# A change to a kernel

A Trainium2 kernel in raw Bass. Each change is traced through the code before it is run; then its result is given, and at the end why.

## The inputs

From the reference program:

~~~python
kernel_name = 'mk_seq_postln_d1_jaxref_r4_d13f98'
_drawn_inputs = setup_inputs
def setup_inputs(seed: int=0):
    np.random.seed(seed)
    _w = jnp.asarray
    def _L0_attn_setup():
        import jax, jax.numpy as jnp
        import numpy as np
        NUM_HEADS = 32
        EPS = 1e-15
        key = jax.random.key(seed)
        k1, k2, k3, k4 = jax.random.split(key, 4)
        B, N, C = (8, 1024, 256)
        x = jax.random.normal(k1, (B, N, C), dtype=jnp.float32)
        qkv_weight = jax.random.normal(k2, (3 * C, C), dtype=jnp.float32) * C ** (-0.5)
        proj_weight = jax.random.normal(k3, (C, C), dtype=jnp.float32) * C ** (-0.5)
        proj_bias = jax.random.normal(k4, (C,), dtype=jnp.float32) * 0.01
        return {'x': x, 'qkv_weight': qkv_weight, 'proj_weight': proj_weight, 'proj_bias': proj_bias}
    _L0_attn_in = _L0_attn_setup()
    def _L0_ffn_setup():
        import jax, jax.numpy as jnp
        import numpy as np
        DIM = 256
        HIDDEN = 768
        SCALE = 1.0 / 127.0
        def _dequant(w_int, dtype):
            return w_int.astype(dtype) * jnp.asarray(SCALE, dtype)
        key = jax.random.key(seed)
        k_x, k_g, k_u, k_d = jax.random.split(key, 4)
        x = jax.random.normal(k_x, (4, 512, DIM), dtype=jnp.float32)
        w_gate = jax.random.randint(k_g, (HIDDEN, DIM), -127, 128, dtype=jnp.int32)
        w_up = jax.random.randint(k_u, (HIDDEN, DIM), -127, 128, dtype=jnp.int32)
        w_down = jax.random.randint(k_d, (DIM, HIDDEN), -127, 128, dtype=jnp.int32)
        return {'x': x, 'w_gate': w_gate, 'w_up': w_up, 'w_down': w_down}
    _L0_ffn_in = _L0_ffn_setup()
    _d = {'L0_attn_x': _L0_attn_in['x'], 'L0_attn_qkv_weight': _L0_attn_in['qkv_weight'], 'L0_attn_proj_weight': _L0_attn_in['proj_weight'], 'L0_attn_proj_bias': _L0_attn_in['proj_bias'], 'L0_ffn_w_gate': _L0_ffn_in['w_gate'], 'L0_ffn_w_up': _L0_ffn_in['w_up'], 'L0_ffn_w_down': _L0_ffn_in['w_down']}
    _x0 = _d['L0_attn_x']
    _d['L0_attn_x'] = jax.random.normal(jax.random.fold_in(jax.random.key(seed), 1), (16, 512, 256), dtype=_x0.dtype)
    del _x0
    return _d
def setup_inputs(seed=0):
    import zlib
    import numpy as np
    out = dict(_drawn_inputs(seed))
    spreads = {}
    factors = {'L0_attn_proj_bias': 4.639}
    for name, (base, spread) in spreads.items():
        noise = np.random.default_rng([zlib.crc32(name.encode()), seed]).standard_normal(out[name].shape)
        drawn = base * np.exp(spread * noise) if base else spread * noise
        out[name] = jnp.asarray(drawn.astype(out[name].dtype))
    for name, factor in factors.items():
        out[name] = (out[name] * factor).astype(out[name].dtype)
    return out
~~~

## The kernel

This version passes the check below.

~~~python
from contextlib import ExitStack
import numpy as np
import concourse.bass as bass
from concourse import mybir
FP32 = mybir.dt.float32
FP32R = mybir.dt.float32r
INT32 = mybir.dt.int32
ALU = mybir.AluOpType
ACT = mybir.ActivationFunctionType
AX = mybir.AxisListType
P = 128
NB, TB = 16, 512
C = 256
HEADS, HD = 32, 8
HID = 768
KC = C // P
HH = HEADS // KC
NT = TB // P
NH = HID // P
BANK = 512
VW = P + 2
NW = P + HH
DEN_EPS = 1e-15
LN_EPS = 1e-5
WSCALE = float(np.float32(1.0 / 127.0))
class Stage:
    def __init__(self, sem, step=1):
        self.sem, self.step = sem, step
    def done(self, instruction):
        return instruction.then_inc(self.sem, self.step)
    def wait(self, engine, b):
        if not isinstance(b, int) or b >= 0:
            engine.wait_ge(self.sem, (b + 1) * self.step)
def build(nc, x, xT, q_w, kv_w, proj_w, bias, gate_w, up_w, down_w, shape_consts, out):
    ctx = ExitStack()
    with ctx:
        def sb(name, shape, dt=FP32):
            return ctx.enter_context(nc.sbuf_tensor(name, shape, dt))
        def stage(name, step=1):
            return Stage(ctx.enter_context(nc.semaphore(name)), step)
        def stages(name, n):
            return [stage(f"{name}{k}") for k in range(n)]
        consts = sb("consts", [P, 2 * P + HH])
        ident = consts[:, 0:P]
        hblock = consts[:, P:2 * P]
        hcol = consts[:, 2 * P:]
        bias_sb = sb("bias_sb", [P, C])
        ones_col = sb("ones_col", [P, 1])
        wq_raw, wkv_raw = sb("wq_raw", [P, KC, C]), sb("wkv_raw", [P, KC, 2 * C])
        wp_raw = sb("wp_raw", [P, KC, C])
        wg_raw = sb("wg_raw", [P, KC, HID], INT32)
        wu_raw = sb("wu_raw", [P, KC, HID], INT32)
        wd_raw = sb("wd_raw", [P, NH, C], INT32)
        wq_hi, wq_lo = sb("wq_hi", [P, KC, C], FP32R), sb("wq_lo", [P, KC, C], FP32R)
        wkv_hi, wkv_lo = sb("wkv_hi", [P, KC, 2 * C], FP32R), sb("wkv_lo", [P, KC, 2 * C], FP32R)
        wp_hi, wp_lo = sb("wp_hi", [P, KC, C], FP32R), sb("wp_lo", [P, KC, C], FP32R)
        wg_hi, wg_lo = sb("wg_hi", [P, KC, HID], FP32R), sb("wg_lo", [P, KC, HID], FP32R)
        wu_hi, wu_lo = sb("wu_hi", [P, KC, HID], FP32R), sb("wu_lo", [P, KC, HID], FP32R)
        wd_hi, wd_lo = sb("wd_hi", [P, NH, C], FP32R), sb("wd_lo", [P, NH, C], FP32R)
        lo_squares = sb("lo_squares", [P, 3])
        lo_flag = sb("lo_flag", [1, 1])
        xT_raw = sb("xT_raw", [P, KC, TB])
        xT_hi, xT_lo = sb("xT_hi", [P, KC, TB], FP32R), sb("xT_lo", [P, KC, TB], FP32R)
        x_raw = sb("x_raw", [P, NT * C])
        xb = sb("xb", [P, NT * C])
        qT, qT_first = sb("qT", [P, KC, TB]), sb("qT_first", [P, KC, TB])
        kv = sb("kv", [P, NT, 2 * KC, VW])
        vk = sb("vk", [P, KC, NW])
        den = sb("den", [P, NT, HEADS])
        rden = sb("rden", [P, NT, HEADS])
        att = sb("att", [P, NT, C])
        attT_hi, attT_lo = sb("attT_hi", [P, KC, TB], FP32R), sb("attT_lo", [P, KC, TB], FP32R)
        r1 = sb("r1", [P, NT, C])
        st1, mv1 = sb("st1", [P, NT, 6]), sb("mv1", [P, NT, 2])
        ve1, rstd1 = sb("ve1", [P, NT]), sb("rstd1", [P, NT])
        x1, x1_last = sb("x1", [P, NT, C]), sb("x1_last", [P, NT, C])
        x1T_hi, x1T_lo = sb("x1T_hi", [P, KC, TB], FP32R), sb("x1T_lo", [P, KC, TB], FP32R)
        silu = sb("silu", [P, 2, TB])
        h = sb("h", [P, NH, TB])
        lo_junk = h[:].rearrange("p j t -> p (j t)")[:, 0:KC * HID]
        h_hi, h_lo = sb("h_hi", [P, NH, TB], FP32R), sb("h_lo", [P, NH, TB], FP32R)
        r2 = sb("r2", [P, NT, C])
        st2, mv2 = sb("st2", [P, NT, 6]), sb("mv2", [P, NT, 2])
        ve2, rstd2 = sb("ve2", [P, NT]), sb("rstd2", [P, NT])
        out_sb, out_last = sb("out_sb", [P, NT, C]), sb("out_last", [P, NT, C])
        minus_half, ln_eps = sb("minus_half", [P, NT]), sb("ln_eps", [P, NT])
        gate_ps = [ctx.enter_context(nc.psum_tensor(f"gate_ps{n}", [P, BANK], FP32)) for n in range(2)]
        up_ps = [ctx.enter_context(nc.psum_tensor(f"up_ps{n}", [P, BANK], FP32)) for n in range(2)]
        abcd = ctx.enter_context(nc.psum_tensor("abcd_ps", [P, 4, BANK], FP32))
        A, B, CC, D = (abcd[:, n, :] for n in range(4))
        num_ps = abcd[:, :, 0:KC * NW].rearrange("p t (k n) -> p t k n", k=KC)
        wq_in, wkv_in, wp_in, wg_in, wu_in, wd_in = (stage(f"{n}_in", 16) for n in ("wq", "wkv", "wp", "wg", "wu", "wd"))
        consts_in, bias_in = stage("consts_in", 16), stage("bias_in", 16)
        wq_hi_ok, wq_lo_ok, wkv_hi_ok, wkv_lo_ok = (stage(f"{n}_ok") for n in ("wq_hi", "wq_lo", "wkv_hi", "wkv_lo"))
        w_hi_ok, wp_lo_ok, ffn_lo_ok = stage("w_hi_ok"), stage("wp_lo_ok"), stages("ffn_lo_ok", 3)
        squares_ok, flag_mm, flag_ok = stages("squares_ok", 3), stage("flag_mm"), stage("flag_ok")
        ones_ok, pool_consts_ok = stage("ones_ok"), stage("pool_consts_ok")
        xT_in, x_in, stored = stage("xT_in", 16), stage("x_in", 16), stage("stored", 16)
        xT_hi_ok, xT_lo_ok, xb_ok = stage("xT_hi_ok"), stage("xT_lo_ok"), stage("xb_ok")
        q_mm, q_ok = stages("q_mm", KC), stages("q_ok", KC)
        kv_mm, kv_ok = stages("kv_mm", NT), stages("kv_ok", NT)
        vk_mm, ksum_ok, vk_ok = stage("vk_mm"), stage("ksum_ok"), stage("vk_ok")
        num_mm, den_ok, rden_ok, att_ok = stage("num_mm"), stage("den_ok"), stage("rden_ok"), stage("att_ok")
        attT_mm, attT_hi_ok, attT_lo_ok = stages("attT_mm", KC), stages("attT_hi_ok", KC), stages("attT_lo_ok", KC)
        proj_mm, r1_ok = stages("proj_mm", 2), stages("r1_ok", 2)
        st1_ok, mv1_ok, ve1_ok, rstd1_ok, x1_ok = (stage(f"{n}_ok") for n in ("st1", "mv1", "ve1", "rstd1", "x1"))
        x1T_mm, x1T_hi_ok, x1T_lo_ok = stages("x1T_mm", KC), stages("x1T_hi_ok", KC), stages("x1T_lo_ok", KC)
        gate_mm, up_mm = stages("gate_mm", NH), stages("up_mm", NH)
        silu_ok, h_ok = stages("silu_ok", NH), stages("h_ok", NH)
        h_hi_ok, h_lo_ok = stages("h_hi_ok", NH), stages("h_lo_ok", NH)
        down_mm, r2_ok = stages("down_mm", 2), stages("r2_ok", 2)
        st2_ok, mv2_ok, ve2_ok, rstd2_ok, out_ok = (stage(f"{n}_ok") for n in ("st2", "mv2", "ve2", "rstd2", "out"))
        st2_pair, mv2_pair, ve2_pair = stages("st2_pair", 2), stages("mv2_pair", 2), stages("ve2_pair", 2)
        rstd2_pair, out_pair = stages("rstd2_pair", 2), stages("out_pair", 2)
        def f32(tile):
            return tile.bitcast(FP32)
        block = ctx.enter_context(nc.Block())
        @block.sync
        def _(sp):
            def load_xT(b):
                xT_lo_ok.wait(sp, b - 1)
                xT_in.done(sp.dma_start(xT_raw[:], xT[b]))
            def step(n):
                any_n = not isinstance(n, int)
                if any_n or n + 1 < NB:
                    load_xT(n + 1)
                if any_n or n >= 2:
                    out_ok.wait(sp, n - 2)
                    stored.done(sp.dma_start(out[n - 2], out_sb[:].rearrange("p t c -> p (t c)")))
                    stored.wait(sp, n - 2)
                if any_n or n < NB:
                    xb_ok.wait(sp, n - 1)
                    x_in.done(sp.dma_start(x_raw[:], x[n]))
            load_xT(0)
            wq_in.done(sp.dma_start(wq_raw[:], q_w))
            wkv_in.done(sp.dma_start(wkv_raw[:], kv_w))
            consts_in.done(sp.dma_start(consts[:], shape_consts))
            x_in.done(sp.dma_start(x_raw[:], x[0]))
            bias_in.done(sp.dma_start(bias_sb[:], bias.partition_broadcast(P)))
            wp_in.done(sp.dma_start(wp_raw[:], proj_w))
            load_xT(1)
            wg_in.done(sp.dma_start(wg_raw[:], gate_w))
            wu_in.done(sp.dma_start(wu_raw[:], up_w))
            wd_in.done(sp.dma_start(wd_raw[:], down_w))
            step(1)
            with sp.Fori(2, NB - 1) as n:
                step(n)
            step(NB - 1)
            step(NB)
            for n in range(2):
                out_pair[n].wait(sp, 0)
                halves = slice(n * 2 * C, (n + 1) * 2 * C)
                stored.done(sp.dma_start(out[NB - 1][:, halves],
                                         out_last[:, 2 * n:2 * n + 2, :].rearrange("p t c -> p (t c)")))
            sp.wait_ge(stored.sem, 16 * (NB + 1))
        @block.gpsimd
        def _(pool):
            nc.gpsimd.memset(ln_eps[:], LN_EPS)
            pool_consts_ok.done(nc.gpsimd.memset(minus_half[:], -0.5))
            def rstd(b, mv, mv_ok, ve, ve_ok, rs, rs_ok, tiles=slice(0, NT)):
                mv_ok.wait(pool, b)
                ve_ok.done(nc.gpsimd.tensor_tensor(ve[:, tiles], mv[:, tiles, 1], ln_eps[:, tiles], ALU.add))
                ve_ok.wait(pool, b)
                rs_ok.done(nc.gpsimd.tensor_tensor(rs[:, tiles], ve[:, tiles], minus_half[:, tiles], ALU.pow))
            def rstd_1(b):
                rstd(b, mv1, mv1_ok, ve1, ve1_ok, rstd1, rstd1_ok)
            def rstd_2(b):
                rstd(b, mv2, mv2_ok, ve2, ve2_ok, rstd2, rstd2_ok)
            def xT_lo_of(b):
                xT_hi_ok.wait(pool, b)
                xT_lo_ok.done(nc.gpsimd.tensor_tensor(xT_lo[:], xT_raw[:], f32(xT_hi[:]), ALU.subtract))
            def xb_of(b):
                x_in.wait(pool, b)
                r1_ok[1].wait(pool, b - 1)
                xb_ok.done(nc.gpsimd.tensor_tensor(
                    xb[:].rearrange("p (t c) -> p t c", t=NT), x_raw[:].rearrange("p (t c) -> p t c", t=NT),
                    bias_sb[:].unsqueeze(1).to_broadcast([P, NT, C]), ALU.add))
            wq_hi_ok.wait(pool, 0)
            wq_lo_ok.done(nc.gpsimd.tensor_tensor(wq_lo[:], wq_raw[:], f32(wq_hi[:]), ALU.subtract))
            pool_consts_ok.wait(pool, 0)
            bias_in.wait(pool, 0)
            xb_of(0)
            rstd_1(0)
            with pool.Fori(1, NB - 1) as i:
                xT_lo_of(i + 1)
                xb_of(i)
                rstd_1(i)
                rstd_2(i - 1)
            xb_of(NB - 1)
            rstd_1(NB - 1)
            rstd_2(NB - 2)
            for n in range(2):
                rstd(0, mv2, mv2_pair[n], ve2, ve2_pair[n], rstd2, rstd2_pair[n], slice(2 * n, 2 * n + 2))
        @block.scalar
        def _(act):
            def relu(dst, src, ok):
                ok.done(nc.scalar.activation(dst, src, ACT.Relu))
            def rounded(dst, src, ok):
                ok.done(nc.scalar.activation(dst, src, ACT.Copy))
            def silu_of(b, *blocks):
                for j in blocks:
                    gate_mm[j].wait(act, b)
                    silu_ok[j].done(nc.scalar.activation(silu[:, j % 2, :], gate_ps[j % 2][:], ACT.Silu, scale=WSCALE))
            def h_hi_of(b, *blocks):
                for j in blocks:
                    h_ok[j].wait(act, b)
                    rounded(h_hi[:, j, :], h[:, j, :], h_hi_ok[j])
            def xT_hi_of(b):
                xT_in.wait(act, b)
                kv_mm[NT - 1].wait(act, b - 1)
                rounded(xT_hi[:], xT_raw[:], xT_hi_ok)
            def q_relu(b, banks=(CC, D), dst=qT):
                for k in range(KC):
                    q_mm[k].wait(act, b)
                    relu(dst[:, k, :], banks[k], q_ok[k])
            def kv_relu(t, b, bank):
                kv_mm[t].wait(act, b)
                relu(kv[:, t, :, 0:P], bank.rearrange("p (n c) -> p n c", c=P), kv_ok[t])
            def T_hi_of(b, T_mm, T_hi, T_hi_ok, banks):
                for k in range(KC):
                    T_mm[k].wait(act, b)
                    rounded(T_hi[:, k, :], banks[k], T_hi_ok[k])
            def attT_hi_of(b):
                T_hi_of(b, attT_mm, attT_hi, attT_hi_ok, (A, B))
            def x1T_hi_of(b, banks=(CC, D)):
                T_hi_of(b, x1T_mm, x1T_hi, x1T_hi_ok, banks)
            nc.scalar.preload_act_table(ACT.Silu)
            wq_in.wait(act, 0)
            rounded(wq_hi[:], wq_raw[:], wq_hi_ok)
            wkv_in.wait(act, 0)
            rounded(wkv_hi[:], wkv_raw[:], wkv_hi_ok)
            q_relu(0, dst=qT_first)
            for t in range(NT):
                kv_relu(t, 0, (A, B)[t % 2])
            xT_hi_of(1)
            q_relu(1, (gate_ps[0][:], gate_ps[1][:]))
            kv_relu(0, 1, up_ps[0][:])
            kv_relu(1, 1, up_ps[1][:])
            attT_hi_of(0)
            kv_relu(2, 1, gate_ps[0][:])
            kv_relu(3, 1, gate_ps[1][:])
            for n, lo in enumerate((wg_lo, wu_lo, wd_lo)):
                ffn_lo_ok[n].wait(act, 0)
                if n:
                    squares_ok[n - 1].wait(act, 0)
                squares_ok[n].done(nc.scalar.activation(
                    lo_junk, f32(lo[:]).rearrange("p a b -> p (a b)"), ACT.Square, accum_out=lo_squares[:, n:n + 1]))
            x1T_hi_of(0, (gate_ps[1][:], up_ps[1][:]))
            def step(i, qkv=True):
                silu_of(i - 1, 0)
                if qkv:
                    xT_hi_of(i + 1)
                h_hi_of(i - 1, 0)
                silu_of(i - 1, 1)
                h_hi_of(i - 1, 1)
                silu_of(i - 1, 2, 3)
                h_hi_of(i - 1, 2, 3)
                attT_hi_of(i)
                silu_of(i - 1, 4, 5)
                h_hi_of(i - 1, 4, 5)
                if qkv:
                    q_relu(i + 1)
                    kv_relu(0, i + 1, A)
                    kv_relu(1, i + 1, B)
                x1T_hi_of(i)
                if qkv:
                    kv_relu(2, i + 1, A)
                    kv_relu(3, i + 1, B)
            with act.Fori(1, NB - 1) as i:
                step(i)
            step(NB - 1, qkv=False)
            silu_of(NB - 1, 0)
            for j in range(NH):
                if j + 1 < NH:
                    silu_of(NB - 1, j + 1)
                h_hi_of(NB - 1, j)
        @block.vector
        def _(dve):
            def rounded(hi, raw, ok, n=0):
                ok.done(nc.vector.tensor_copy(hi, raw))
                ok.wait(dve, n)
            def minus_hi(lo, raw, hi):
                return nc.vector.tensor_tensor(lo, raw, f32(hi), ALU.subtract)
            def h_of(b, *blocks):
                for j in blocks:
                    silu_ok[j].wait(dve, b)
                    up_mm[j].wait(dve, b)
                    h_ok[j].done(nc.vector.scalar_tensor_tensor(
                        out=h[:, j, :], in0=up_ps[j % 2][:], scalar=WSCALE, in1=silu[:, j % 2, :],
                        op0=ALU.mult, op1=ALU.mult))
            def h_lo_of(b, *blocks):
                for j in blocks:
                    h_hi_ok[j].wait(dve, b)
                    h_lo_ok[j].done(minus_hi(h_lo[:, j, :], h[:, j, :], h_hi[:, j, :]))
            def xT_lo_of(b):
                xT_hi_ok.wait(dve, b)
                xT_lo_ok.done(minus_hi(xT_lo[:], xT_raw[:], xT_hi[:]))
            def vk_of(b):
                vk_mm.wait(dve, b)
                vkv = A[:, 0:KC * VW].rearrange("p (k n) -> p k n", k=KC)
                nc.vector.tensor_tensor(vk[:, :, 0:P], vkv[:, :, 0:P],
                                        hblock.unsqueeze(1).to_broadcast([P, KC, P]), ALU.mult)
                vk_ok.done(nc.vector.tensor_tensor(vk[:, :, P:NW], vkv[:, :, P:P + 1].to_broadcast([P, KC, HH]),
                                                   hcol.unsqueeze(1).to_broadcast([P, KC, HH]), ALU.mult))
            def att_of(b):
                num_mm.wait(dve, b)
                den_ok.done(nc.vector.tensor_scalar(
                    den[:].rearrange("p t (k n) -> p t k n", k=KC), num_ps[:, :, :, P:NW], DEN_EPS, None, ALU.add))
                den_ok.wait(dve, b)
                rden_ok.done(nc.vector.reciprocal(rden[:], den[:]))
                rden_ok.wait(dve, b)
                for t in range(NT):
                    last = nc.vector.tensor_tensor(
                        att[:, t, :].rearrange("p (k n e) -> p k n e", k=KC, e=HD),
                        num_ps[:, t, :, 0:P].rearrange("p k (n e) -> p k n e", e=HD),
                        rden[:, t, :].rearrange("p (k n) -> p k n", k=KC).unsqueeze(3).to_broadcast([P, KC, HH, HD]),
                        ALU.mult)
                att_ok.done(last)
            def T_lo_of(b, T_hi_ok, T_lo_ok, T_hi, T_lo, banks):
                for k in range(KC):
                    T_hi_ok[k].wait(dve, b)
                    T_lo_ok[k].done(minus_hi(T_lo[:, k, :], banks[k], T_hi[:, k, :]))
            def attT_lo_of(b):
                T_lo_of(b, attT_hi_ok, attT_lo_ok, attT_hi, attT_lo, (A, B))
            def x1T_lo_of(b, banks=(CC, D)):
                T_lo_of(b, x1T_hi_ok, x1T_lo_ok, x1T_hi, x1T_lo, banks)
            def pair(tile, n):
                return tile[:, 2 * n:2 * n + 2, :].rearrange("p t c -> p (t c)")
            def stats(st, r, n, ok=None):
                for t in (2 * n, 2 * n + 1):
                    last = nc.vector.bn_stats(st[:, t, :], r[:, t, :])
                if ok:
                    ok.done(last)
            def aggregated(st, mv, ok, tiles=range(NT)):
                for t in tiles:
                    last = nc.vector.bn_aggr(mv[:, t, :], st[:, t, :])
                ok.done(last)
            def r1_of(b):
                xb_ok.wait(dve, b)
                for n in range(2):
                    proj_mm[n].wait(dve, b)
                    r1_ok[n].done(nc.vector.tensor_tensor(pair(r1, n), (CC, D)[n],
                                                          xb[:, n * 2 * C:(n + 1) * 2 * C], ALU.add))
                    r1_ok[n].wait(dve, b)
                    stats(st1, r1, n, st1_ok if n else None)
            def r2_add(b, n, x1_of_b):
                down_mm[n].wait(dve, b)
                r2_ok[n].done(nc.vector.scalar_tensor_tensor(
                    out=pair(r2, n), in0=(A, B)[n], scalar=WSCALE, in1=pair(x1_of_b, n), op0=ALU.mult, op1=ALU.add))
            def normed(dst, r, mv, rs, ok, tiles=range(NT)):
                for t in tiles:
                    last = nc.vector.tensor_scalar(dst[:, t, :], r[:, t, :], mv[:, t, 0:1], rs[:, t:t + 1],
                                                   ALU.subtract, ALU.mult)
                ok.done(last)
            def x1_of(b, dst):
                rstd1_ok.wait(dve, b)
                normed(dst, r1, mv1, rstd1, x1_ok)
            def out_of(b):
                rstd2_ok.wait(dve, b)
                normed(out_sb, r2, mv2, rstd2, out_ok)
            xT_in.wait(dve, 0)
            xT_hi_ok.done(nc.vector.tensor_copy(xT_hi[:], xT_raw[:]))
            xT_lo_of(0)
            wkv_hi_ok.wait(dve, 0)
            wkv_lo_ok.done(minus_hi(wkv_lo[:], wkv_raw[:], wkv_hi[:]))
            nc.vector.memset(kv[:, :, :, P:VW], 1.0)
            ones_ok.done(nc.vector.memset(ones_col[:], 1.0))
            wp_in.wait(dve, 0)
            rounded(wp_hi[:], wp_raw[:], w_hi_ok, 0)
            wp_lo_ok.done(minus_hi(wp_lo[:], wp_raw[:], wp_hi[:]))
            wg_in.wait(dve, 0)
            rounded(wg_hi[:], wg_raw[:], w_hi_ok, 1)
            ffn_lo_ok[0].done(minus_hi(wg_lo[:], wg_raw[:], wg_hi[:]))
            xT_lo_of(1)
            consts_in.wait(dve, 0)
            vk_of(0)
            wu_in.wait(dve, 0)
            rounded(wu_hi[:], wu_raw[:], w_hi_ok, 2)
            ffn_lo_ok[1].done(minus_hi(wu_lo[:], wu_raw[:], wu_hi[:]))
            att_of(0)
            attT_lo_of(0)
            wd_in.wait(dve, 0)
            rounded(wd_hi[:], wd_raw[:], w_hi_ok, 3)
            ffn_lo_ok[2].done(minus_hi(wd_lo[:], wd_raw[:], wd_hi[:]))
            r1_of(0)
            st1_ok.wait(dve, 0)
            aggregated(st1, mv1, mv1_ok)
            vk_of(1)
            x1_of(0, x1)
            flag_mm.wait(dve, 0)
            flag_ok.done(nc.vector.reduce_sum(lo_flag[:], up_ps[0][0:1, 0:3], AX.X))
            x1T_lo_of(0, (gate_ps[1][:], up_ps[1][:]))
            def second_part(i):
                h_of(i - 1, 2, 3)
                h_lo_of(i - 1, 2, 3)
                attT_lo_of(i)
                h_of(i - 1, 4, 5)
                h_lo_of(i - 1, 4, 5)
                r1_of(i)
                st1_ok.wait(dve, i)
                r2_add(i - 1, 0, x1)
                aggregated(st1, mv1, mv1_ok)
                r2_ok[0].wait(dve, i - 1)
                stats(st2, r2, 0)
                r2_add(i - 1, 1, x1)
                r2_ok[1].wait(dve, i - 1)
                stats(st2, r2, 1, st2_ok)
                st2_ok.wait(dve, i - 1)
                x1_of(i, x1)
                aggregated(st2, mv2, mv2_ok)
                out_of(i - 1)
                x1T_lo_of(i)
            att_of(1)
            for j in range(2):
                h_of(0, j)
                h_lo_of(0, j)
            second_part(1)
            with dve.Fori(2, NB - 1) as i:
                h_of(i - 1, 0)
                h_lo_of(i - 1, 0)
                vk_of(i)
                h_of(i - 1, 1)
                h_lo_of(i - 1, 1)
                att_of(i)
                second_part(i)
            i = NB - 1
            h_of(i - 1, 0)
            h_lo_of(i - 1, 0)
            vk_of(i)
            h_of(i - 1, 1)
            h_lo_of(i - 1, 1)
            att_of(i)
            h_of(i - 1, 2, 3)
            h_lo_of(i - 1, 2, 3)
            attT_lo_of(i)
            h_of(i - 1, 4, 5)
            h_lo_of(i - 1, 4, 5)
            r1_of(i)
            st1_ok.wait(dve, i)
            aggregated(st1, mv1, mv1_ok)
            x1_of(i, x1_last)
            r2_add(i - 1, 0, x1)
            x1T_lo_of(i)
            r2_ok[0].wait(dve, i - 1)
            stats(st2, r2, 0)
            r2_add(i - 1, 1, x1)
            r2_ok[1].wait(dve, i - 1)
            stats(st2, r2, 1, st2_ok)
            st2_ok.wait(dve, i - 1)
            aggregated(st2, mv2, mv2_ok)
            i = NB
            h_of(i - 1, 0, 1)
            stored.wait(dve, i - 3)
            out_of(i - 2)
            for j in range(NH):
                if j >= 1 and j + 1 < NH:
                    h_of(i - 1, j + 1)
                h_lo_of(i - 1, j)
            for n in range(2):
                tiles = range(2 * n, 2 * n + 2)
                r2_add(i - 1, n, x1_last)
                r2_ok[n].wait(dve, i - 1)
                stats(st2, r2, n, st2_pair[n])
                st2_pair[n].wait(dve, 0)
                aggregated(st2, mv2, mv2_pair[n], tiles)
            for n in range(2):
                rstd2_pair[n].wait(dve, 0)
                normed(out_last, r2, mv2, rstd2, out_pair[n], range(2 * n, 2 * n + 2))
        @block.tensor
        def _(pe):
            mm = nc.tensor.matmul
            flag = pe.alloc_register("ffn_weights_need_lo")
            def add_up(dst, pairs, start=True, stop=True):
                for n, (lhsT, rhs) in enumerate(pairs):
                    last = mm(dst, lhsT, rhs, start=start and n == 0, stop=stop and n == len(pairs) - 1)
                return last
            def q_of(b, banks=(CC, D), free=None):
                for k in range(KC):
                    o = slice(k * P, (k + 1) * P)
                    if free:
                        free[k].wait(pe, b - 1)
                    add_up(banks[k], [(wq_hi[:, c, o], xt[:, c, :]) for c in range(KC) for xt in (xT_hi, xT_lo)],
                           stop=False)
                    if isinstance(b, int) and b == 0 and k == 0:
                        wq_lo_ok.wait(pe, 0)
                    q_mm[k].done(add_up(banks[k], [(wq_lo[:, c, o], xT_hi[:, c, :]) for c in range(KC)], start=False))
            def kv_of(t, b, bank):
                tok = slice(t * P, (t + 1) * P)
                kv_mm[t].done(add_up(bank, [p for c in range(KC) for p in (
                    (xT_lo[:, c, tok], wkv_hi[:, c, :]),
                    (xT_hi[:, c, tok], wkv_hi[:, c, :]),
                    (xT_hi[:, c, tok], wkv_lo[:, c, :]))]))
            def vk_of(b):
                kv_ok[NT - 1].wait(pe, b)
                for k in range(KC):
                    vk_mm_last = add_up(A[:, k * VW:(k + 1) * VW],
                                        [(kv[:, t, k, 0:P], kv[:, t, KC + k, :]) for t in range(NT)])
                vk_mm.done(vk_mm_last)
            def num_of(b, q=qT):
                vk_ok.wait(pe, b)
                q_ok[KC - 1].wait(pe, b)
                for t in range(NT):
                    for k in range(KC):
                        last = mm(abcd[:, t, k * NW:(k + 1) * NW], q[:, k, t * P:(t + 1) * P], vk[:, k, :],
                                  start=True, stop=True)
                num_mm.done(last)
            def transposed(src, banks, mms):
                for k in range(KC):
                    for t in range(NT):
                        last = nc.tensor.transpose(banks[k][:, t * P:(t + 1) * P], src[:, t, k * P:(k + 1) * P], ident)
                    mms[k].done(last)
            def attT_of(b):
                att_ok.wait(pe, b)
                transposed(att, (A, B), attT_mm)
            def x1T_of(b, src, banks=(CC, D)):
                x1_ok.wait(pe, b)
                transposed(src, banks, x1T_mm)
            def proj_of(b):
                attT_lo_ok[KC - 1].wait(pe, b)
                for t in range(NT):
                    tok = slice(t * P, (t + 1) * P)
                    last = add_up((CC, D)[t // 2][:, (t % 2) * C:(t % 2 + 1) * C], [p for c in range(KC) for p in (
                        (attT_lo[:, c, tok], wp_hi[:, c, :]),
                        (attT_hi[:, c, tok], wp_hi[:, c, :]),
                        (attT_hi[:, c, tok], wp_lo[:, c, :]))])
                    if t % 2:
                        proj_mm[t // 2].done(last)
            def gate_up(b, *blocks):
                for j in blocks:
                    if j == 0:
                        x1T_lo_ok[KC - 1].wait(pe, b)
                    if j >= 2:
                        h_ok[j - 2].wait(pe, b)
                    o = slice(j * P, (j + 1) * P)
                    gate_hi, up_hi, gate_lo, up_lo = (
                        [(w[:, c, o], x1T[:, c, :]) for c in range(KC) for x1T in (x1T_hi, x1T_lo)]
                        for w in (wg_hi, wu_hi, wg_lo, wu_lo))
                    gate, up = gate_ps[j % 2][:], up_ps[j % 2][:]
                    add_up(gate, gate_hi[:-1], stop=False)
                    add_up(up, up_hi[:-1], stop=False)
                    with pe.If_ne(flag, 0):
                        add_up(gate, gate_lo, start=False, stop=False)
                        add_up(up, up_lo, start=False, stop=False)
                    gate_mm[j].done(add_up(gate, gate_hi[-1:], start=False))
                    up_mm[j].done(add_up(up, up_hi[-1:], start=False))
            def down_of(b, tiles=range(NT)):
                for t in tiles:
                    tok = slice(t * P, (t + 1) * P)
                    dst = (A, B)[t // 2][:, (t % 2) * C:(t % 2 + 1) * C]
                    for j in range(NH):
                        if t == 0:
                            h_lo_ok[j].wait(pe, b)
                        if j == NH - 1:
                            with pe.If_ne(flag, 0):
                                add_up(dst, [(part[:, jj, tok], wd_lo[:, jj, :]) for jj in range(NH)
                                             for part in (h_hi, h_lo)], start=False, stop=False)
                        last = add_up(dst, [(h_hi[:, j, tok], wd_hi[:, j, :]), (h_lo[:, j, tok], wd_hi[:, j, :])],
                                      start=j == 0, stop=j == NH - 1)
                    if t % 2:
                        down_mm[t // 2].done(last)
            def last_part(i):
                down_of(i - 1)
                xT_lo_ok.wait(pe, i + 1)
                q_of(i + 1, free=r1_ok)
                for t in range(2):
                    r2_ok[t].wait(pe, i - 1)
                    kv_of(t, i + 1, (A, B)[t])
                q_ok[KC - 1].wait(pe, i + 1)
                x1T_of(i, x1)
                for t in range(2, NT):
                    kv_ok[t - 2].wait(pe, i + 1)
                    kv_of(t, i + 1, (A, B)[t % 2])
            def first_part(i):
                gate_up(i - 1, 0)
                vk_of(i)
                gate_up(i - 1, 1)
                num_of(i)
            def middle_part(i):
                gate_up(i - 1, 2, 3)
                attT_of(i)
                gate_up(i - 1, 4, 5)
                proj_of(i)
            wq_hi_ok.wait(pe, 0)
            xT_lo_ok.wait(pe, 0)
            q_of(0)
            wkv_lo_ok.wait(pe, 0)
            for t in range(NT):
                kv_ok[t % 2].wait(pe, 0 if t >= 2 else -1)
                kv_of(t, 0, (A, B)[t % 2])
            ones_ok.wait(pe, 0)
            vk_of(0)
            xT_lo_ok.wait(pe, 1)
            q_of(1, (gate_ps[0][:], gate_ps[1][:]))
            num_of(0, qT_first)
            kv_of(0, 1, up_ps[0][:])
            kv_of(1, 1, up_ps[1][:])
            consts_in.wait(pe, 0)
            attT_of(0)
            for t in range(2, NT):
                q_ok[t - 2].wait(pe, 1)
                kv_of(t, 1, gate_ps[t - 2][:])
            wp_lo_ok.wait(pe, 0)
            proj_of(0)
            vk_of(1)
            r1_ok[1].wait(pe, 0)
            num_of(1)
            squares_ok[2].wait(pe, 0)
            flag_mm.done(mm(up_ps[0][0:1, 0:3], ones_col[:], lo_squares[:], start=True, stop=True))
            x1T_of(0, x1, (gate_ps[1][:], up_ps[1][:]))
            flag_ok.wait(pe, 0)
            pe.reg_load(flag, lo_flag[:].bitcast(INT32))
            gate_up(0, 0, 1)
            middle_part(1)
            last_part(1)
            with pe.Fori(2, NB - 1) as i:
                first_part(i)
                middle_part(i)
                last_part(i)
            i = NB - 1
            first_part(i)
            middle_part(i)
            down_of(i - 1, range(0, NT - 1))
            x1T_of(i, x1_last)
            down_of(i - 1, range(NT - 1, NT))
            gate_up(i, *range(NH))
            r2_ok[1].wait(pe, i - 1)
            down_of(i)
def kernel(L0_attn_x, L0_attn_qkv_weight, L0_attn_proj_weight, L0_attn_proj_bias,
           L0_ffn_w_gate, L0_ffn_w_up, L0_ffn_w_down):
    import concourse.bacc as bacc
    from concourse.bass_utils import run_bass_kernel_spmd
    def blocks(w):
        w = np.asarray(w)
        return np.ascontiguousarray(w.T.reshape(w.shape[1] // P, P, w.shape[0]).transpose(1, 0, 2))
    x = np.ascontiguousarray(np.asarray(L0_attn_x))
    head = np.arange(P) // HD
    arrays = {
        "x_tok": x.reshape(NB, P, NT * C),
        "x_chan": np.ascontiguousarray(x.reshape(NB, P, NT, KC, P).transpose(0, 4, 3, 2, 1)).reshape(NB, P, KC, TB),
        "w_q": blocks(np.asarray(L0_attn_qkv_weight)[:C]),
        "w_kv": blocks(np.asarray(L0_attn_qkv_weight)[C:]),
        "w_proj": blocks(L0_attn_proj_weight),
        "b_proj": np.asarray(L0_attn_proj_bias),
        "w_gate": blocks(L0_ffn_w_gate),
        "w_up": blocks(L0_ffn_w_up),
        "w_down": blocks(L0_ffn_w_down),
        "shape_consts": np.concatenate([np.eye(P), head[:, None] == head[None, :], head[:, None] == np.arange(HH)],
                                       axis=1).astype(np.float32),
    }
    nc = bacc.Bacc("TRN2", target_bir_lowering=False, num_devices=1)
    args = [nc.dram_tensor(n, a.shape, mybir.dt.from_np(a.dtype), kind="ExternalInput").ap() for n, a in arrays.items()]
    out = nc.dram_tensor("out", (NB, P, NT * C), FP32, kind="ExternalOutput").ap()
    build(nc, *args, out)
    result = run_bass_kernel_spmd(nc, [arrays], core_ids=[0])
    return result.results[0]["out"].reshape(x.shape)
~~~

## The check

Each version is built for the chip and then run in the instruction-level simulator with its race detector on. The run must end, and the outputs must be finite and agree with the reference within bounds. A version can fail by a data race, a semaphore race, a deadlock, NaN or inf, wrong values, a read of memory that it has not written, or a refusal by the build. The simulator fills memory that was never written with NaN and refuses most reads of bytes that still belong to an earlier tile. The race detector takes semaphore waits and drains, with what follows from them, as order. Queue order serves between TensorE's matmuls and transposes, except in the row-tile case below; on another engine it does not order a compute instruction's write after an earlier compute instruction's read, whatever the distance. It also counts as data races, when nothing orders them, two engines on one PSUM bank and 32-partition quadrant, reads included; two matmuls from different row tiles of one tiling mode into one bank and quadrant; and two Pool instructions in which different Q7 cores both read or both write the same 16 partitions, the cores being counted from each operand's start partition. A wait on an engine's compute instruction covers its earlier compute instructions. Most reads of SBUF or PSUM bytes last written under another tensor's name are refused, padding included.

## Change 1, to the kernel above

~~~diff
--- before.py
+++ after.py
@@ -110,8 +110,15 @@
         h_hi_ok, h_lo_ok = stages("h_hi_ok", NH), stages("h_lo_ok", NH)
         down_mm, r2_ok = stages("down_mm", 2), stages("r2_ok", 2)
         st2_ok, mv2_ok, ve2_ok, rstd2_ok, out_ok = (stage(f"{n}_ok") for n in ("st2", "mv2", "ve2", "rstd2", "out"))
-        st2_pair, mv2_pair, ve2_pair = stages("st2_pair", 2), stages("mv2_pair", 2), stages("ve2_pair", 2)
-        rstd2_pair, out_pair = stages("rstd2_pair", 2), stages("out_pair", 2)
+        xT_half_in, xT_hi_half, xT_lo_half = ([stage(f"{n}_half"), n_ok] for n, n_ok in (
+            ("xT_in", xT_in), ("xT_hi", xT_hi_ok), ("xT_lo", xT_lo_ok)))
+        xT_half_in[0].step = xT_in.step
+        st1_pair, mv1_pair, ve1_pair = stages("st1_pair", 2), stages("mv1_pair", 2), stages("ve1_pair", 2)
+        rstd1_pair, x1_pair = stages("rstd1_pair", 2), stages("x1_pair", 2)
+        down_tile, r2_tile, st2_tile = stages("down_tile", NT), stages("r2_tile", NT), stages("st2_tile", NT)
+        mv2_tile, ve2_tile = stages("mv2_tile", NT), stages("ve2_tile", NT)
+        rstd2_tile, out_tile = stages("rstd2_tile", NT), stages("out_tile", NT)
+        last_tiles = (0, 2, 1, 3)
         def f32(tile):
             return tile.bitcast(FP32)
         block = ctx.enter_context(nc.Block())
@@ -131,8 +138,9 @@
                 if any_n or n < NB:
                     xb_ok.wait(sp, n - 1)
                     x_in.done(sp.dma_start(x_raw[:], x[n]))
-            load_xT(0)
+            xT_half_in[0].done(sp.dma_start(xT_raw[:, 0, :], xT[0][:, 0, :]))
             wq_in.done(sp.dma_start(wq_raw[:], q_w))
+            xT_half_in[1].done(sp.dma_start(xT_raw[:, 1, :], xT[0][:, 1, :]))
             wkv_in.done(sp.dma_start(wkv_raw[:], kv_w))
             consts_in.done(sp.dma_start(consts[:], shape_consts))
             x_in.done(sp.dma_start(x_raw[:], x[0]))
@@ -147,12 +155,10 @@
                 step(n)
             step(NB - 1)
             step(NB)
-            for n in range(2):
-                out_pair[n].wait(sp, 0)
-                halves = slice(n * 2 * C, (n + 1) * 2 * C)
-                stored.done(sp.dma_start(out[NB - 1][:, halves],
-                                         out_last[:, 2 * n:2 * n + 2, :].rearrange("p t c -> p (t c)")))
-            sp.wait_ge(stored.sem, 16 * (NB + 1))
+            for t in last_tiles:
+                out_tile[t].wait(sp, 0)
+                stored.done(sp.dma_start(out[NB - 1][:, t * C:(t + 1) * C], out_last[:, t, :]))
+            sp.wait_ge(stored.sem, 16 * (NB - 1 + NT))
         @block.gpsimd
         def _(pool):
             nc.gpsimd.memset(ln_eps[:], LN_EPS)
@@ -187,10 +193,11 @@
                 rstd_1(i)
                 rstd_2(i - 1)
             xb_of(NB - 1)
-            rstd_1(NB - 1)
+            for n in range(2):
+                rstd(0, mv1, mv1_pair[n], ve1, ve1_pair[n], rstd1, rstd1_pair[n], slice(2 * n, 2 * n + 2))
             rstd_2(NB - 2)
-            for n in range(2):
-                rstd(0, mv2, mv2_pair[n], ve2, ve2_pair[n], rstd2, rstd2_pair[n], slice(2 * n, 2 * n + 2))
+            for t in last_tiles:
+                rstd(0, mv2, mv2_tile[t], ve2, ve2_tile[t], rstd2, rstd2_tile[t], slice(t, t + 1))
         @block.scalar
         def _(act):
             def relu(dst, src, ok):
@@ -335,14 +342,19 @@
                 for t in tiles:
                     last = nc.vector.bn_aggr(mv[:, t, :], st[:, t, :])
                 ok.done(last)
-            def r1_of(b):
+            def r1_of(b, pairs=False):
                 xb_ok.wait(dve, b)
                 for n in range(2):
                     proj_mm[n].wait(dve, b)
                     r1_ok[n].done(nc.vector.tensor_tensor(pair(r1, n), (CC, D)[n],
                                                           xb[:, n * 2 * C:(n + 1) * 2 * C], ALU.add))
                     r1_ok[n].wait(dve, b)
-                    stats(st1, r1, n, st1_ok if n else None)
+                    if pairs:
+                        stats(st1, r1, n, st1_pair[n])
+                        st1_pair[n].wait(dve, 0)
+                        aggregated(st1, mv1, mv1_pair[n], range(2 * n, 2 * n + 2))
+                    else:
+                        stats(st1, r1, n, st1_ok if n else None)
             def r2_add(b, n, x1_of_b):
                 down_mm[n].wait(dve, b)
                 r2_ok[n].done(nc.vector.scalar_tensor_tensor(
@@ -358,9 +370,11 @@
             def out_of(b):
                 rstd2_ok.wait(dve, b)
                 normed(out_sb, r2, mv2, rstd2, out_ok)
-            xT_in.wait(dve, 0)
-            xT_hi_ok.done(nc.vector.tensor_copy(xT_hi[:], xT_raw[:]))
-            xT_lo_of(0)
+            for c in range(KC):
+                xT_half_in[c].wait(dve, 0)
+                xT_hi_half[c].done(nc.vector.tensor_copy(xT_hi[:, c, :], xT_raw[:, c, :]))
+                xT_hi_half[c].wait(dve, 0)
+                xT_lo_half[c].done(minus_hi(xT_lo[:, c, :], xT_raw[:, c, :], xT_hi[:, c, :]))
             wkv_hi_ok.wait(dve, 0)
             wkv_lo_ok.done(minus_hi(wkv_lo[:], wkv_raw[:], wkv_hi[:]))
             nc.vector.memset(kv[:, :, :, P:VW], 1.0)
@@ -435,10 +449,10 @@
             attT_lo_of(i)
             h_of(i - 1, 4, 5)
             h_lo_of(i - 1, 4, 5)
-            r1_of(i)
-            st1_ok.wait(dve, i)
-            aggregated(st1, mv1, mv1_ok)
-            x1_of(i, x1_last)
+            r1_of(i, pairs=True)
+            for n in range(2):
+                rstd1_pair[n].wait(dve, 0)
+                normed(x1_last, r1, mv1, rstd1, x1_pair[n], range(2 * n, 2 * n + 2))
             r2_add(i - 1, 0, x1)
             x1T_lo_of(i)
             r2_ok[0].wait(dve, i - 1)
@@ -456,16 +470,21 @@
                 if j >= 1 and j + 1 < NH:
                     h_of(i - 1, j + 1)
                 h_lo_of(i - 1, j)
-            for n in range(2):
-                tiles = range(2 * n, 2 * n + 2)
-                r2_add(i - 1, n, x1_last)
-                r2_ok[n].wait(dve, i - 1)
-                stats(st2, r2, n, st2_pair[n])
-                st2_pair[n].wait(dve, 0)
-                aggregated(st2, mv2, mv2_pair[n], tiles)
-            for n in range(2):
-                rstd2_pair[n].wait(dve, 0)
-                normed(out_last, r2, mv2, rstd2, out_pair[n], range(2 * n, 2 * n + 2))
+            for n, t in enumerate(last_tiles):
+                down_tile[t].wait(dve, 0)
+                r2_tile[t].done(nc.vector.scalar_tensor_tensor(
+                    out=r2[:, t, :], in0=(A, B)[t // 2][:, (t % 2) * C:(t % 2 + 1) * C], scalar=WSCALE,
+                    in1=x1_last[:, t, :], op0=ALU.mult, op1=ALU.add))
+                r2_tile[t].wait(dve, 0)
+                st2_tile[t].done(nc.vector.bn_stats(st2[:, t, :], r2[:, t, :]))
+                st2_tile[t].wait(dve, 0)
+                aggregated(st2, mv2, mv2_tile[t], (t,))
+                if n:
+                    before = last_tiles[n - 1]
+                    rstd2_tile[before].wait(dve, 0)
+                    normed(out_last, r2, mv2, rstd2, out_tile[before], (before,))
+            rstd2_tile[t].wait(dve, 0)
+            normed(out_last, r2, mv2, rstd2, out_tile[t], (t,))
         @block.tensor
         def _(pe):
             mm = nc.tensor.matmul
@@ -479,8 +498,11 @@
                     o = slice(k * P, (k + 1) * P)
                     if free:
                         free[k].wait(pe, b - 1)
-                    add_up(banks[k], [(wq_hi[:, c, o], xt[:, c, :]) for c in range(KC) for xt in (xT_hi, xT_lo)],
-                           stop=False)
+                    for c in range(KC):
+                        if isinstance(b, int) and b == 0:
+                            xT_lo_half[c].wait(pe, 0)
+                        add_up(banks[k], [(wq_hi[:, c, o], xt[:, c, :]) for xt in (xT_hi, xT_lo)],
+                               start=c == 0, stop=False)
                     if isinstance(b, int) and b == 0 and k == 0:
                         wq_lo_ok.wait(pe, 0)
                     q_mm[k].done(add_up(banks[k], [(wq_lo[:, c, o], xT_hi[:, c, :]) for c in range(KC)], start=False))
@@ -543,19 +565,22 @@
                         add_up(up, up_lo, start=False, stop=False)
                     gate_mm[j].done(add_up(gate, gate_hi[-1:], start=False))
                     up_mm[j].done(add_up(up, up_hi[-1:], start=False))
+            def down_part(b, t, blocks):
+                tok = slice(t * P, (t + 1) * P)
+                dst = (A, B)[t // 2][:, (t % 2) * C:(t % 2 + 1) * C]
+                for j in blocks:
+                    if t == 0:
+                        h_lo_ok[j].wait(pe, b)
+                    if j == NH - 1:
+                        with pe.If_ne(flag, 0):
+                            add_up(dst, [(part[:, jj, tok], wd_lo[:, jj, :]) for jj in range(NH)
+                                         for part in (h_hi, h_lo)], start=False, stop=False)
+                    last = add_up(dst, [(h_hi[:, j, tok], wd_hi[:, j, :]), (h_lo[:, j, tok], wd_hi[:, j, :])],
+                                  start=j == 0, stop=j == NH - 1)
+                return last
             def down_of(b, tiles=range(NT)):
                 for t in tiles:
-                    tok = slice(t * P, (t + 1) * P)
-                    dst = (A, B)[t // 2][:, (t % 2) * C:(t % 2 + 1) * C]
-                    for j in range(NH):
-                        if t == 0:
-                            h_lo_ok[j].wait(pe, b)
-                        if j == NH - 1:
-                            with pe.If_ne(flag, 0):
-                                add_up(dst, [(part[:, jj, tok], wd_lo[:, jj, :]) for jj in range(NH)
-                                             for part in (h_hi, h_lo)], start=False, stop=False)
-                        last = add_up(dst, [(h_hi[:, j, tok], wd_hi[:, j, :]), (h_lo[:, j, tok], wd_hi[:, j, :])],
-                                      start=j == 0, stop=j == NH - 1)
+                    last = down_part(b, t, range(NH))
                     if t % 2:
                         down_mm[t // 2].done(last)
             def last_part(i):
@@ -581,7 +606,6 @@
                 gate_up(i - 1, 4, 5)
                 proj_of(i)
             wq_hi_ok.wait(pe, 0)
-            xT_lo_ok.wait(pe, 0)
             q_of(0)
             wkv_lo_ok.wait(pe, 0)
             for t in range(NT):
@@ -620,11 +644,23 @@
             first_part(i)
             middle_part(i)
             down_of(i - 1, range(0, NT - 1))
-            x1T_of(i, x1_last)
+            for n in range(2):
+                x1_pair[n].wait(pe, 0)
+                for k in range(KC):
+                    for t in (2 * n, 2 * n + 1):
+                        last = nc.tensor.transpose((CC, D)[k][:, t * P:(t + 1) * P],
+                                                   x1_last[:, t, k * P:(k + 1) * P], ident)
+                    if n:
+                        x1T_mm[k].done(last)
             down_of(i - 1, range(NT - 1, NT))
             gate_up(i, *range(NH))
             r2_ok[1].wait(pe, i - 1)
-            down_of(i)
+            for t in last_tiles[:2]:
+                down_part(i, t, range(NH - 1))
+            for t in last_tiles[:2]:
+                down_tile[t].done(down_part(i, t, range(NH - 1, NH)))
+            for t in last_tiles[2:]:
+                down_tile[t].done(down_part(i, t, range(NH)))
 def kernel(L0_attn_x, L0_attn_qkv_weight, L0_attn_proj_weight, L0_attn_proj_bias,
            L0_ffn_w_gate, L0_ffn_w_up, L0_ffn_w_down):
     import concourse.bacc as bacc
~~~

### Trace

1. Hunks in order.
- Semaphores: the five `*2_pair`/`out_pair` lists (10) go. Added are three `_half` stages, five `*1_pair` lists (10), seven `*_tile` lists (28), and `last_tiles = (0, 2, 1, 3)`.
- SP: `load_xT(0)` is split into two half loads. The final stores are per tile and the final wait is `16 * (NB - 1 + NT)`.
- Pool: `rstd_1(NB - 1)` becomes two pairs and the last rstd2 is per tile.
- DVE `r1_of` gains `pairs`. The prologue makes `xT_hi`/`xT_lo` per half. Batch 15 makes `x1_last` per pair. The tail reads banks A and B per tile.
- PE `q_of` is split per `c`. `down_part` is factored out and `xT_lo_ok.wait(pe, 0)` is removed. The `x1_last` transposes are per pair into CC and D. The last down projection is reordered over A and B.

2. Semaphore count. The old total: 6+2+4+5+5+2+3+3 = 30; q 4, kv 8, vk 3, num 4, attT 6, proj/r1 4, five singles 5, x1T 6 give 40, so 70. The six NH lists give 36, so 106. down/r2 4, five singles 5 and pairs 10 make 125. The new total is 125 − 10 + 3 + 10 + 28 = 156. The Trainium skill's "Trainium Kernel Development and Optimization" gives 256 semaphores per core. How many of them the builder reserves is not in the printed lines; 156 leaves 100.

3. Half loads. Do the old counters keep their values? `xT_half_in = [xT_in_half, xT_in]`, and the first gets step 16. Half 1 raises `xT_in` to 16, as `load_xT(0)` did. `xT_hi_half[1]` is `xT_hi_ok` and `xT_lo_half[1]` is `xT_lo_ok`; each gets one increment for batch 0. `load_xT(1)` waits `xT_lo_ok >= 1`, a DVE instruction after both reads of half 0, and that wait covers DVE's earlier instructions. Only one DMA is in flight per semaphore. Counts for b ≥ 1 are unchanged.

4. `q_of(0)`. For k=0, c=0 waits on `xT_lo_half` ≥ 1 and c=1 on `xT_lo_ok` ≥ 1, so the removed wait reappears before half 1 is read. `start=c == 0` with `n == 0` sets start on the first matmul only, the same flag sequence as before for every b. In the loop b is a register and the `isinstance` test skips the wait; `last_part` still has `xT_lo_ok.wait(pe, i + 1)`. `xT_hi_of(1)` on ACT waits `kv_mm[3]` ≥ 1, which follows those PE waits, so its overwrite is ordered.

5. Batch 15 LayerNorm 1 by pairs. DVE for n=0 adds CC into r1, runs `bn_stats`, waits `st1_pair[0]` and aggregates into `mv1[:, 0:2]`. n=1 does the same with D. Pool waits `mv1_pair[n]`, writes `ve1`, waits `ve1_pair[n]` and writes `rstd1`. The earlier reader of `rstd1`, `x1_of(14)` on DVE, precedes the aggregate that Pool waits on. PE waits `x1_pair[0]`, raised after both `r1_ok` adds, so the transposes into CC and D follow DVE's reads of those banks. `x1T_mm[k]` gets its 16th increment at n=1. For k=0 that is after the last write to CC, so ACT reads CC while PE no longer writes it. Nobody still waits on a 16th value of `x1_ok`, `mv1_ok` or `st1_ok`. Is there a cycle? Pool's pairs come before `rstd_2(14)`, and DVE needs `rstd1_pair` before it produces `mv2_ok` for batch 14, so the orders agree.

6. Last down projection, PSUM flags. Tile t writes `(A, B)[t // 2]`, columns `(t % 2) * 256` onward. The PE order is tile 0 j=0..4 (A, 0:256), tile 2 j=0..4 (B, 0:256), tile 0 j=5, tile 2 j=5, tile 1 j=0..5 (A, 256:512), tile 3 (B, 256:512). The interleaved groups 0 and 2 lie in different banks, so neither start clears the other's bits. Tile 1's start clears bank A's bits after tile 0 has finished; the data stay. Tile 2's reads of `h_lo` follow tile 0's waits `h_lo_ok[j]` in PE order: j=0..4 in the first loop, j=5 in the second. The sums come out right.

7. Last down projection, bank access. `down_tile[0].done(...)` sits on tile 0's last matmul and `down_tile[2]` on tile 2's. Next comes `down_tile[t].done(down_part(i, t, range(NH)))` for t=1. In `down_part` the only wait is under `if t == 0`, so for t=1 there is none, and 12 matmuls write `A[:, 256:512]` on all 128 partitions. On DVE the first trip has t=0: `down_tile[0].wait(dve, 0)`, then `scalar_tensor_tensor` with `in0=A[:, 0:256]`, raising `r2_tile[0]`. Does anything order that read against tile 1's matmuls?
- DVE has waited only for tile 0's last matmul; tile 1's are issued later, so the read is not after them.
- PE's last waits are `r2_ok[1].wait(pe, i - 1)` (batch 14's add) and `h_lo_ok[5]`, both DVE instructions before the read. `r2_tile` is waited on only by DVE itself, so the writes are not after the read.

The Trainium skill's "PSUM — Partial Sum Buffer" states that two engines on one bank and quadrant collide even at disjoint columns, and that guarding must go by bank, not by address. A is one 512-column fp32 bank of `abcd`. The old code raised `down_mm[n]` only at odd t, after both tiles of a bank, and that guard is gone. The read of tile 0 and the writes of tile 1 are unordered on bank A in all four quadrants.

8. The same holds on bank B. DVE's second trip reads `B[:, 0:256]` after `down_tile[2]` only, while tile 3's matmuls write `B[:, 256:512]` with no PE wait. The reads of tiles 1 and 3 follow the last writes to their banks and are ordered.

9. Rest of the tail. Per tile, DVE waits `r2_tile`, then `st2_tile`, and aggregates; Pool handles tiles in the order 0, 2, 1, 3. DVE normalises `before` one trip late and tile 3 after the loop, so `out_tile` rises in the order 0, 2, 1, 3, matching SP. Stores: batches 0..14 give 15 and the tiles give 4, so 19 × 16 = `16 * (15 + 4)`. `stored.wait(sp, 14)` is met before the four tile stores are issued, and the final wait is for the full total. The overwrite of `r2` follows `out_of(14)` through `h_lo_ok[5]` → PE → `down_tile`, which covers the earlier DVE reads.

10. Weighing. Counts, accumulation flags and wait orders close, and no deadlock or semaphore fault was found. The semaphore total fits the hardware number. The fault of steps 7 and 8 is a missing order, not a matter of timing: no semaphore chain joins DVE's read of tile 0 with PE's writes of tile 1 on bank A. The detector counts that as a data race on any schedule. The run is expected to reach the tail and stop there on a PSUM bank conflict, on A first and B after it.

Verdict before the run: it fails with a data race (chance of passing: 4 in 100).

### Result

The version failed with a data race.

~~~text
PsumBankConflict: PSUM bank conflict (core 0): DVE READ(abcd_ps) and the earlier PE WRITE(abcd_ps) both use PSUM bank 4, partitions 0-31, and nothing orders them: the earlier instruction is PE instruction #2997 and engine DVE is only synchronized with PE instructions through #2983.
Prior Instruction I-2166 :  PE Matmult out=[dt.float32@abcd_ps_set+256:[[2048, 128], [1, 256]]] in=[dt.float32r@wd_hi_set+1280:[[1536, 128], [1, 256]], dt.float32r@h_lo_set+2688:[[3072, 128], [1, 128]]] start_tensor_calc=False stop_tensor_calc=True tile_size=(128, 128) tile_position=(0, 0)  update:S[down_tile1]++1
Current Instruction I-749 : DVE TensorScalarPtr wait:S[down_tile0]>=1 out=[dt.float32@r2_set:[[1024, 128], [1, 256]]] in=[dt.float32@abcd_ps_set:[[2048, 128], [1, 256]], 0.007874015718698502, dt.float32@x1_last_set:[[1024, 128], [1, 256]]] op0=AluOpType.mult reverse0=False op1=AluOpType.add reverse1=False apply_transpose=False is_tensor_scalar_addr=False is_scalar_tensor_tensor=True is_tensor_tensor_scan=False negate_second_output=False  update:S[r2_tile0]++1
~~~

## Trying a fix

Step 7 found this: bank 4 is A, I-2166 is tile 1's last matmul (`down_tile1`, PE #2997), and I-749 is tile 0's read, which waits only for `down_tile0`. Step 8 names bank B's twin. PE must wait for `r2_tile[0]` and `r2_tile[2]` before tiles 1 and 3.

~~~diff
--- before.py
+++ after.py
@@ -661,4 +661,5 @@
                 down_tile[t].done(down_part(i, t, range(NH - 1, NH)))
             for t in last_tiles[2:]:
+                r2_tile[t - 1].wait(pe, 0)
                 down_tile[t].done(down_part(i, t, range(NH)))
 def kernel(L0_attn_x, L0_attn_qkv_weight, L0_attn_proj_weight, L0_attn_proj_bias,
~~~

Tile 1 now starts after DVE's read of tile 0, and tile 3 after its read of tile 2, so each bank changes hands through a semaphore. DVE raises `r2_tile[0]` and `r2_tile[2]` needing only `down_tile[0]` and `down_tile[2]`, plus its own tile 0 work, so no cycle appears. No semaphore is added. What remains is a fault later in the tail, among the last tiles or stores, that this stop hid; steps 6 and 9 leave little room for one. Chance of passing: 92 in 100.

The patched version passed the check.

The run confirms that the patched version passes the check; it was not run on a chip. The patch cures the fault at both banks, though neither wait was tested alone. It gives up the overlap of tile 1's matmuls with DVE's read of tile 0, and tile 3's with tile 2's. "PE must wait" is too strong: DVE could instead wait for `down_tile[1]` before reading tile 0 and `down_tile[3]` before tile 2.

## Why change 1 failed

The message reports two engines on one bank and quadrant with nothing ordering them, and the Trainium skill's "PSUM — Partial Sum Buffer" has the rule for the chip: two engines on one bank and quadrant at the same time collide even at disjoint columns. Before the change, `down_of` also packed two tiles per bank, but raised `down_mm` only `if t % 2`, after both tiles.

A chip would be harmed if the accesses overlap (not run): that page reports `PSUM_COLLISION`, status 1004, and mostly wrong reads.

The trace in hindsight. Step 7 decided it and named the reported pair. Its "12 matmuls" counts the path without the `If_ne(flag, 0)` branch, which would add 12; it fits the message's gap of 14 (2997 − 2983), with two more for the end of tile 2.

Step 2 rested on the builder's unprinted semaphore reserve. The recount gives 125 and 156, and the build accepted them.

Step 8's second fault follows from the code but was not run, as the simulator stopped at A; the "B after it" of step 10 was therefore not seen. The patched version orders that pair too, through `r2_tile[2]`.

To carry over. When a change moves a matmul-done semaphore from once per PSUM bank to once per tile, list the bank of each tile and check that no later matmul writes that bank and quadrant unordered with the reader. Disjoint columns do not separate two engines on one bank and quadrant, whether they read or write.
